# A change to a kernel

A Trainium2 kernel in raw Bass. Each change is traced through the code before it is run; then its result is given, and at the end why.

## The inputs

From the reference program:

~~~python
kernel_name = 'mk_prb_d1_jaxref_r8_8197c9'
_drawn_inputs = setup_inputs
def setup_inputs(seed: int=0):
    np.random.seed(seed)
    _w = jnp.asarray
    def _L0_attn_setup():
        import jax, jax.numpy as jnp
        import numpy as np
        D_MODEL = 256
        H = 16
        D_K = D_MODEL // H
        key = jax.random.key(seed)
        ks = jax.random.split(key, 9)
        b, n, d = (2, 256, D_MODEL)
        s = 1.0 / np.sqrt(d)
        return {'x': jax.random.normal(ks[0], (b, n, d), jnp.float32), 'Wq': jax.random.normal(ks[1], (d, d), jnp.float32) * s, 'bq': jax.random.normal(ks[2], (d,), jnp.float32) * 0.01, 'Wk': jax.random.normal(ks[3], (d, d), jnp.float32) * s, 'bk': jax.random.normal(ks[4], (d,), jnp.float32) * 0.01, 'Wv': jax.random.normal(ks[5], (d, d), jnp.float32) * s, 'bv': jax.random.normal(ks[6], (d,), jnp.float32) * 0.01, 'Wo': jax.random.normal(ks[7], (d, d), jnp.float32) * s, 'bo': jax.random.normal(ks[8], (d,), jnp.float32) * 0.01}
    _L0_attn_in = _L0_attn_setup()
    def _L0_ffn_setup():
        import jax, jax.numpy as jnp
        import numpy as np
        H = 256
        E = 16
        K = 4
        I = 176
        IS = 176 * 2
        B, S = (1, 128)
        key = jax.random.key(seed)
        ks = jax.random.split(key, 9)
        scale = 0.02
        return {'hidden_states': jax.random.normal(ks[0], (B, S, H), dtype=jnp.float32), 'gate_w': jax.random.normal(ks[1], (E, H), dtype=jnp.float32) * scale, 'w_gate': jax.random.normal(ks[2], (E, H, I), dtype=jnp.float32) * scale, 'w_up': jax.random.normal(ks[3], (E, H, I), dtype=jnp.float32) * scale, 'w_down': jax.random.normal(ks[4], (E, I, H), dtype=jnp.float32) * scale, 'sw_gate': jax.random.normal(ks[5], (H, IS), dtype=jnp.float32) * scale, 'sw_up': jax.random.normal(ks[6], (H, IS), dtype=jnp.float32) * scale, 'sw_down': jax.random.normal(ks[7], (IS, H), dtype=jnp.float32) * scale}
    _L0_ffn_in = _L0_ffn_setup()
    _d = {'L0_attn_x': _L0_attn_in['x'], 'L0_attn_Wq': _L0_attn_in['Wq'], 'L0_attn_bq': _L0_attn_in['bq'], 'L0_attn_Wk': _L0_attn_in['Wk'], 'L0_attn_bk': _L0_attn_in['bk'], 'L0_attn_Wv': _L0_attn_in['Wv'], 'L0_attn_bv': _L0_attn_in['bv'], 'L0_attn_Wo': _L0_attn_in['Wo'], 'L0_attn_bo': _L0_attn_in['bo'], 'L0_ffn_gate_w': _L0_ffn_in['gate_w'], 'L0_ffn_w_gate': _L0_ffn_in['w_gate'], 'L0_ffn_w_up': _L0_ffn_in['w_up'], 'L0_ffn_w_down': _L0_ffn_in['w_down'], 'L0_ffn_sw_gate': _L0_ffn_in['sw_gate'], 'L0_ffn_sw_up': _L0_ffn_in['sw_up'], 'L0_ffn_sw_down': _L0_ffn_in['sw_down']}
    _x0 = _d['L0_attn_x']
    _d['L0_attn_x'] = jax.random.normal(jax.random.fold_in(jax.random.key(seed), 1), (4, 1024, 256), dtype=_x0.dtype)
    del _x0
    return _d
def setup_inputs(seed=0):
    import zlib
    import numpy as np
    out = dict(_drawn_inputs(seed))
    spreads = {}
    factors = {'L0_attn_bq': 64.0,
     'L0_attn_bk': 64.0,
     'L0_attn_bv': 36.409,
     'L0_attn_bo': 39.848,
     'L0_ffn_gate_w': 8.0,
     'L0_ffn_w_gate': 8.0,
     'L0_ffn_w_up': 8.0,
     'L0_ffn_w_down': 7.998,
     'L0_ffn_sw_gate': 2.907,
     'L0_ffn_sw_up': 2.878,
     'L0_ffn_sw_down': 2.875,
     'L0_attn_Wq': 3.5,
     'L0_attn_Wk': 3.512,
     'L0_attn_Wv': 2.761}
    for name, (base, spread) in spreads.items():
        noise = np.random.default_rng([zlib.crc32(name.encode()), seed]).standard_normal(out[name].shape)
        drawn = base * np.exp(spread * noise) if base else spread * noise
        out[name] = jnp.asarray(drawn.astype(out[name].dtype))
    for name, factor in factors.items():
        out[name] = (out[name] * factor).astype(out[name].dtype)
    return out
~~~

## The kernel

This version passes the check below. Parts that the changes do not touch are left out, as marked.

~~~python
from contextlib import ExitStack
import concourse.bass as bass
from concourse import mybir
F32 = mybir.dt.float32
F16 = mybir.dt.float16
BF16 = mybir.dt.bfloat16
I32 = mybir.dt.int32
U32 = mybir.dt.uint32
ALU = mybir.AluOpType
ACT = mybir.ActivationFunctionType
AX = mybir.AxisListType
P = 128
# ... lines 13 to 17 left out
ONES = 1024.0
HALVES = 2
TERMS = 3
NB = 3
MASKED = -1e30
LN_EPS = 1e-5
def token_mixer_with_experts(nc, x, wq, bq, wk, bk, wv, bv, wo, bo,
                             gate_w, w_gate, w_up, w_down, sw_gate, sw_up, sw_down, out):
    B, N, D = x.shape
    T = B * N
    E, _, I = w_gate.shape
    SH = sw_gate.shape[1] // I
    EW = E + SH
    H, DK = 16, D // 16
    TOPK = 4
    HC = D // P
    IP = I // 2
    TT = T // P
    CH = 512
    NCH = T // CH
    TPC = CH // P
# ... lines 39 to 59 left out
    with keep:
        def alloc(ctx):
            def sb(name, shape, dt=F32):
                return ctx.enter_context(nc.sbuf_tensor(name, shape, dt))
            def ps(name, shape, dt=F32):
                return ctx.enter_context(nc.psum_tensor(name, shape, dt))
            def sem(name):
                return ctx.enter_context(nc.semaphore(name))
            return sb, ps, sem
        sb, _, sem = alloc(keep)
# ... lines 70 to 81 left out
        Qs = sb("Qs", [P, NB, 2, N], F16)
        Ks = sb("Ks", [P, NB, 2, N], F16)
        Vs = sb("Vs", [P, NB, KT * VW + 2 * DK])
        qk_in = [sem(f"qk_in{i}") for i in range(NB)]
        v_in = [sem(f"v_in{i}") for i in range(NB)]
# ... lines 87 to 92 left out
        s.D, s.T, s.E, s.I, s.SH, s.EW, s.H, s.DK = D, T, E, I, SH, EW, H, DK
        s.TOPK, s.HC, s.IP, s.TT, s.CH, s.NCH, s.TPC, s.HG = TOPK, HC, IP, TT, CH, NCH, TPC, HG
        s.NG, s.KT, s.QC, s.UT, s.RS, s.STK, s.STM = NG, KT, QC, UT, RS, STK, STM
        s.EARLY = NCH - 1
        s.VW, s.Qs, s.Ks, s.Vs, s.qk_in, s.v_in, s.acc_d = VW, Qs, Ks, Vs, qk_in, v_in, acc_d
# ... lines 98 to 102 left out
def wait_apart(eng, sem, value, passed):
    eng.wait_ge(sem, value)
    eng.sem_inc(passed, 1)
def load_keys_and_queries(sp, s, g):
    b, hg, buf = g // s.HG, g % s.HG, g % NB
    for e in range(2):
        for dst, src, blocks in ((s.Ks, s.k_d, ((0, 0), (1, 1), (2, 0))), (s.Qs, s.q_d, ((0, 0), (1, 0), (2, 1)))):
# ... lines 110 to 114 left out
def load_values(sp, s, g):
    b, hg, buf = g // s.HG, g % s.HG, g % NB
    sp.dma_start(s.Vs[:, buf, 0:s.KT * s.VW], s.v_d[b, hg]).then_inc(s.v_in[buf], 16)
def prepare(nc, s):
    D, E, HC, H, DK, TT, TPC, CH, NCH = s.D, s.E, s.HC, s.H, s.DK, s.TT, s.TPC, s.CH, s.NCH
    I, IP, HG, SH = s.I, s.IP, s.HG, s.SH
    MO = D // P
    assert SH == 2 and NCH % 2 == 0 and NCH >= 6 and s.QC == 2 and s.HG == 2 * MO
    with ExitStack() as ctx:
        sb, ps, sem = s.alloc(ctx)
# ... lines 125 to 127 left out
        gT32 = sb("gT32", [P, HC, E])
# ... lines 129 to 135 left out
        XR = sb("XR", [P, 2, TPC, 2, D], F16)
        XT = sb("XT", [P, 2, TPC, 2, HC, P], F16)
        st6 = sb("st6", [P, TPC, 6])
        mv = sb("mv", [P, TPC, 2])
        rv = sb("rv", [P, TPC])
        re_ = sb("re_", [P, TPC])
        rstd = sb("rstd", [P, TPC])
        nw = sb("nw", [P, 3, TPC])
        rfin = sb("rfin", [P, TPC])
        F = sb("F", [P, 2, CH])
        F2 = sb("F2", [P, 4, HALVES, CH], F16)
        V = sb("V", [P, HG * TPC * 4, DK + 1])
        Vg = V[:, :, :].rearrange("p (g j h) e -> p g j h e", g=HG, j=TPC)
        tp = [ps(f"tp{i}", [P, 2, 4 * P], F16) for i in range(2)]
        qk = [ps(f"qk{i}", [P, CH]) for i in range(2)]
        vp = [ps(f"vp{i}", [P, 2, D]) for i in range(2)]
        lg = ps("lg", [P, TPC, E])
        gt = ps("gt", [P, HC, E])
        sp_passed = sem("sp_passed"); dve_passed = sem("dve_passed")
        const_set = sem("const_set"); const_made = sem("const_made"); wo_clear = sem("wo_clear"); wo_in = sem("wo_in")
        gu_in = [sem(f"gu_in{i}") for i in range(SH)]; hi_made = sem("hi_made"); lo_made = sem("lo_made")
        w_in = sem("w_in"); w_scaled = sem("w_scaled"); b_in = sem("b_in"); w_hi = sem("w_hi"); w_lo = sem("w_lo"); v_ones = sem("v_ones"); k_ones = sem("k_ones"); half_made = sem("half_made"); b_scaled = sem("b_scaled")
        gt_done = sem("gt_done"); gt_out = sem("gt_out")
        x_in = [sem("x_in0"), sem("x_in1")]
        stats = sem("stats"); aggr = sem("aggr"); ve_done = sem("ve_done"); rv_done = sem("rv_done")
        rstd_done = sem("rstd_done"); nw_done = sem("nw_done"); xn_done = sem("xn_done"); xhi = sem("xhi"); xlo = sem("xlo")
        turned = sem("turned"); xt_done = sem("xt_done")
        qk_done = sem("qk_done"); f1_done = sem("f1_done"); f2_done = sem("f2_done"); v_done = sem("v_done"); v_out = sem("v_out")
        lg_done = sem("lg_done"); lg_out = sem("lg_out")
        xr_st = sem("xr_st"); xt_st = sem("xt_st"); qk_st = [sem(f"qk_st{i}") for i in range(4)]; v_st = sem("v_st")
        block = ctx.enter_context(nc.Block())
        def flat(w):
            return w.rearrange("p c n -> p (c n)")
        def over_steps(eng, step):
            for p in range(2):
                step(p, p, True, False)
            with eng.Fori(1, NCH // 2 - 1) as cc:
                for p in range(2):
                    step(cc * 2 + p, p, False, False)
            for p in range(2):
                step(NCH - 2 + p, p, False, True)
        def more(p, last):
            return not (last and p == 1)
        @block.sync
        def _(sp):
            for i, w in enumerate((s.wq, s.wk, s.wv)):
                sp.dma_start(w32[:, i], w.rearrange("(c p) n -> p c n", p=P)).then_inc(w_in, 16)
            sp.dma_start(g32[:, :], s.gate_w).then_inc(b_in, 16)
            for i, b in enumerate((s.bq, s.bk)):
                for hg in range(HG):
                    m, g = hg // 2, hg % 2
                    sp.dma_start(bqk[g * P // 2:(g + 1) * P // 2, i, m:m + 1],
                                 b.rearrange("(g j e r o) -> g e r j o", g=HG, j=2, e=2, o=1)[hg],
                                 allow_slow_non_contiguous=True).then_inc(b_in, 16)
            sp.dma_start(bvb[:, :], s.bv.rearrange("(a n) -> a n", a=1).broadcast_to([P, D])).then_inc(b_in, 16)
            sp.wait_ge(wo_clear, 1)
            for hg in range(HG):
                for h in range(4):
                    r = (4 * hg + h) * DK
                    sp.dma_start(s.woP[32 * h:32 * h + DK, hg, :], s.wo[r:r + DK, :]).then_inc(wo_in, 16)
            sp.dma_start(s.woP[DK:DK + 1, 0, :], s.bo.rearrange("(a n) -> a n", a=1)).then_inc(wo_in, 16)
            def store_rows(c, p):
                wait_apart(sp, xlo, TPC * (c + 1), sp_passed)
                sp.dma_start(s.xrow_d[bass.ds(c * CH, CH), :].rearrange("(j p) d -> p j d", p=P),
                             XR[:, p].rearrange("p j a d -> p j (a d)")).then_inc(xr_st, 16)
            def step(c, p, first, last):
                wait_apart(sp, xt_done, TPC * (c + 1), sp_passed)
                sp.dma_start(s.xcol_d[bass.ds(c * TPC, TPC)].rearrange("j p f -> p j f"),
                             XT[:, p].rearrange("p j a c t -> p j (a c t)")).then_inc(xt_st, 16)
                for i in range(4):
                    dst, m = (s.q_d, s.k_d)[i // MO], i % MO
                    b = c // 2 if isinstance(c, int) else (c - p) // 2
                    wait_apart(sp, f2_done, 4 * c + i + 1, sp_passed)
                    sp.dma_start(dst[bass.ds(b, 1), :, 2 * m:2 * m + 2, :, :, :, p * CH:(p + 1) * CH]
                                 .rearrange("o a g e r j t -> (o g e r j) a t"), F2[:, i]).then_inc(qk_st[i], 16)
                    if i == 0 and more(p, last):
                        store_rows(c + 1, 1 - p)
                wait_apart(sp, v_out, 2 * HG * (c + 1), sp_passed)
                b = c // 2 if isinstance(c, int) else (c - p) // 2
                w = TPC * s.VW
                sp.dma_start(s.v_d[bass.ds(b, 1), :, :, p * w:(p + 1) * w].rearrange("o g p x -> p (o g) x"),
                             V[:, :, :].rearrange("p (g x) e -> p g (x e)", g=HG)).then_inc(v_st, 16)
            store_rows(0, 0)
            over_steps(sp, step)
            sp.wait_ge(wo_in, 16 * (4 * HG + 1))
            sp.wait_ge(xr_st, 16 * NCH)
            sp.wait_ge(xt_st, 16 * NCH)
            for i in range(4):
                sp.wait_ge(qk_st[i], 16 * NCH)
            sp.wait_ge(v_st, 16 * NCH)
        @block.gpsimd
        def _(pool):
            def load_x(p, src):
                pool.dma_start(X[:, p], src.rearrange("(j p) d -> p j d", p=P)).then_inc(x_in[p], 16)
            def load_expert(n, g, u, d):
                pool.dma_start(gu[:, n, :, 0, :], g.rearrange("(c p) i -> p c i", p=P)).then_inc(gu_in[n], 16)
                pool.dma_start(gu[:, n, :, 1, :], u.rearrange("(c p) i -> p c i", p=P)).then_inc(gu_in[n], 16)
                pool.dma_start(dn[:, n], d.rearrange("(c p) n -> p c n", p=IP)).then_inc(gu_in[n], 16)
            for p in range(2):
                load_x(p, s.xf[p * CH:(p + 1) * CH, :])
            for t in (s.ident16, s.ident):
                pool.memset(t[:, :], 0.0)
            for t in (s.idh, s.maskq):
                pool.memset(t[:, :, :], 0.0)
            last = pool.memset(s.keepk[:, :], 3.0e38)
            last.then_inc(const_set, 1)
            pool.wait_ge(const_set, 1)
            for t in (s.ident16, s.ident):
                last = pool.affine_select(out=t[:, :], in_=t[:, :], compare_op=ALU.not_equal, fill=1.0, base=0,
                                          pattern=[[-1, P]], channel_multiplier=1)
            last.then_inc(const_made, 1)
            for n in range(SH):
                c = slice(n * I, (n + 1) * I)
                load_expert(n, s.sw_gate[:, c], s.sw_up[:, c], s.sw_down[c, :])
            pool.memset(V[:, :, DK:DK + 1], 1.0).then_inc(v_ones, 1)
# ... lines 251 to 258 stand in the diff
                    part = t[64 * e:64 * e + 64]
                    pool.affine_select(out=part, in_=part, compare_op=compare, fill=fill, base=0,
                                       pattern=[[64 * sign, 2], [-sign, P]], channel_multiplier=sign)\
                        .then_inc(half_made, 1)
                    halved[0] += 1
                    pool.wait_ge(half_made, halved[0])
            halved = [0]
            halves(s.idh, ALU.not_equal, 1.0, 1)
            halves(s.maskq, ALU.is_ge, MASKED, 1)
            pool.affine_select(out=s.keepk[:, :], in_=s.keepk[:, :], compare_op=ALU.is_ge, fill=0.0, base=0,
                               pattern=[[1, P]], channel_multiplier=-1).then_inc(const_made, 1)
            pool.wait_ge(const_made, 2)
            def step(c, p, first, last):
# ... lines 272 to 282 stand in the diff
            e = slice(e, e + 1) if isinstance(e, int) else bass.ds(e, 1)
            return ([one(s.gu_w[:, e, a]).rearrange("p c (a i) -> p c a i", a=2) for a in range(2)],
                    [one(s.dn_w[:, e, a]) for a in range(2)])
        @block.scalar
        def _(act):
            def root(c):
                act.wait_ge(rv_done, c + 1)
                act.activation(rstd[:, :], rv[:, :], ACT.Sqrt, scale=XS * XS).then_inc(rstd_done, 1)
            def rows_high(c, p):
                for j in range(TPC):
                    act.wait_ge(xn_done, TPC * c + j + 1)
                    if j == 0 and not (isinstance(c, int) and c < 2):
                        act.wait_ge(xr_st, 16 * (c - 1))
                    act.activation(XR[:, p, j, 0], XN[:, j], ACT.Copy).then_inc(xhi, 1)
            def columns(c, p):
                for j in range(TPC):
                    if j % 2 == 0:
                        act.wait_ge(turned, TPC * c + j + 2)
                    if j == 0 and not (isinstance(c, int) and c < 2):
                        act.wait_ge(xt_st, 16 * (c - 1))
                        act.wait_ge(v_done, 2 * (c - 1))
                    act.activation(XT[:, p, j].rearrange("p a c t -> p (a c t)"), tp[j // 2][:, j % 2],
                                   ACT.Copy).then_inc(xt_done, 1)
            def weights_high(e, n, loads):
                (gh, _), (dh, _) = expert_parts(e)
                act.wait_ge(gu_in[n], 48 * loads)
                act.activation(gh, gu[:, n], ACT.Copy, scale=WS).then_inc(hi_made, 1)
                act.activation(dh, dn[:, n], ACT.Copy, scale=WS).then_inc(hi_made, 1)
            def product(c, i):
                act.wait_ge(qk_done, 4 * c + i + 1)
                if i >= 2 or not (isinstance(c, int) and c == 0):
                    act.wait_ge(f2_done, 4 * c + i - 1)
                bias = bqk[:, i // 2, i % MO:i % MO + 1]
                act.activation(F[:, i % 2], qk[i % 2][:, :], ACT.Identity, scale=QS / (XS * WS), bias=bias)
                if not (isinstance(c, int) and c == 0):
                    act.wait_ge(qk_st[i], 16 * c)
# ... lines 319 to 329 stand in the diff
                act.activation(s.logits[:, bass.ds(c * TPC, TPC), :], lg[:, :, :], ACT.Copy,
                               scale=1.0 / (XS * WS)).then_inc(lg_out, 1)
                if more(p, last):
                    columns(c + 1, 1 - p)
                if isinstance(c, int) and c == 0:
                    for n in range(SH):
# ... lines 336 to 342 stand in the diff
                    to = F[:, i, h * D:(h + 1) * D].rearrange("p (g e r j) -> p e g r j", g=HG, e=2, j=2)
                    of = w32[:, i, h].rearrange("p (g j e r) -> p e g r j", g=HG, e=2, j=2)
                    for e in range(2):
                        act.activation(to[:, e], of[:, e], ACT.Copy, scale=WS).then_inc(w_scaled, 1)
            for i in range(2):
# ... lines 348 to 358 stand in the diff
            def newton(c, i, ins):
                ins.then_inc(nw_done, 1)
                dve.wait_ge(nw_done, 4 * c + i + 1)
            def variances(c, p):
                dve.wait_ge(x_in[p], (c // 2 + 1) * 16 if isinstance(c, int) else (c + 2 - p) * 8)
                for j in range(TPC):
                    dve.bn_stats(st6[:, j], X[:, p, j]).then_inc(stats, 1)
                if not (isinstance(c, int) and c == 0):
                    dve.wait_ge(xn_done, TPC * c)
                for j in range(TPC):
                    wait_apart(dve, stats, TPC * c + j + 1, dve_passed)
                    dve.bn_aggr(mv[:, j], st6[:, j]).then_inc(aggr, 1)
                dve.wait_ge(aggr, TPC * (c + 1))
                dve.tensor_scalar(re_[:, :], mv[:, :, 1], LN_EPS, None, ALU.add).then_inc(ve_done, 1)
                dve.wait_ge(ve_done, c + 1)
                dve.reciprocal(rv[:, :], re_[:, :]).then_inc(rv_done, 1)
            def normalise(c, p):
                dve.wait_ge(rstd_done, c + 1)
                newton(c, 0, dve.tensor_tensor(nw[:, 0], rstd[:, :], rstd[:, :], ALU.mult))
                newton(c, 1, dve.tensor_tensor(nw[:, 1], nw[:, 0], re_[:, :], ALU.mult))
                newton(c, 2, dve.tensor_scalar(nw[:, 2], nw[:, 1], -0.5 / (XS * XS), 1.5, ALU.mult, ALU.add))
                newton(c, 3, dve.tensor_tensor(rfin[:, :], rstd[:, :], nw[:, 2], ALU.mult))
                if not (isinstance(c, int) and c == 0):
                    dve.wait_ge(xlo, TPC * c)
# ... lines 383 to 385 left out
            def rows_low(c, p):
                for j in range(TPC):
                    dve.wait_ge(xhi, TPC * c + j + 1)
                    dve.tensor_tensor(XR[:, p, j, 1], XN[:, j], XR[:, p, j, 0], ALU.subtract).then_inc(xlo, 1)
            def low_half(c, i):
                dve.wait_ge(f1_done, 4 * c + i + 1)
                dve.tensor_tensor(F2[:, i, 1], F[:, i % 2], F2[:, i, 0], ALU.subtract).then_inc(f2_done, 1)
            def values(c, i):
                dve.wait_ge(v_done, 2 * c + i + 1)
                if i == 0 and not (isinstance(c, int) and c == 0):
                    dve.wait_ge(v_st, 16 * c)
                for g in range(HG):
                    gc = slice(4 * g * DK, 4 * (g + 1) * DK)
                    dve.scalar_tensor_tensor(
                        out=Vg[:, g, 2 * i:2 * i + 2, :, 0:DK],
                        in0=vp[i][:, :, gc].rearrange("p j (h e) -> p j h e", h=4), scalar=1.0 / (XS * WS),
                        in1=bvb[:, gc].rearrange("p (j h e) -> p j h e", j=1, h=4).broadcast_to([P, 2, 4, DK]),
                        op0=ALU.mult, op1=ALU.add).then_inc(v_out, 1)
            def weights_low(e, n, k):
                (gh, gl), (dh, dl) = expert_parts(e)
                dve.wait_ge(hi_made, 2 * k + 1)
                dve.scalar_tensor_tensor(out=gl, in0=gu[:, n], scalar=WS, in1=gh,
                                         op0=ALU.mult, op1=ALU.subtract).then_inc(lo_made, 1)
                dve.wait_ge(hi_made, 2 * k + 2)
                dve.scalar_tensor_tensor(out=dl, in0=dn[:, n], scalar=WS, in1=dh,
# ... lines 411 to 424 stand in the diff
                    for n in range(SH):
# ... lines 426 to 448 stand in the diff
            def turn(c, p):
                for j in range(TPC):
                    pe.wait_ge(xlo, TPC * c + j + 1)
                    if j == 0 and not (isinstance(c, int) and c == 0):
                        pe.wait_ge(xt_done, TPC * c)
                    for a in range(2):
                        for h in range(HC):
                            o = (a * HC + h) * P
                            last = pe.transpose(tp[j // 2][:, j % 2, o:o + P],
                                                XR[:, p, j, a, h * P:(h + 1) * P], s.ident16[:, :])
                    last.then_inc(turned, 1)
            def step(c, p, first, last):
                began = not (isinstance(c, int) and c == 0)
                pe.wait_ge(xt_done, TPC * (c + 1))
                for i in range(4):
                    w, m = i // MO, i % MO
                    if i >= 2 or began:
                        pe.wait_ge(f1_done, 4 * c + i - 1)
                    n = 0
                    for a, b in PASSES:
                        for h in range(HC):
                            x = pe.matmul(qk[i % 2][:, :], w16[:, w, a, h, m * P:(m + 1) * P],
# ... lines 471 to 476 stand in the diff
                    terms = [(a, b, h) for a in range(2) for b in range(2) for h in range(HC)]
                    for n, (a, b, h) in enumerate(terms):
                        x = pe.matmul(lg[:, j], XT[:, p, j, a, h], g16[:, b, h], start=n == 0,
# ... lines 480 to 487 stand in the diff
                        n = 0
                        for a, b in PASSES:
                            for h in range(HC):
                                x = pe.matmul(vp[i][:, j], XT[:, p, 2 * i + j, a, h], w16[:, 2, b, h],
# ... lines 492 to 503 stand in the diff
    TT, E, TOPK, UT, RS = s.TT, s.E, s.TOPK, s.UT, s.RS
    with ExitStack() as ctx:
        sb, ps, sem = s.alloc(ctx)
        mx = sb("mx", [P, TT])
        sh = sb("sh", [P, TT, E])
        ex = sb("ex", [P, TT, E])
        sm = sb("sm", [P, TT])
        rs = sb("rs", [P, TT])
        sc = sb("sc", [P, TT, E])
        top8 = sb("top8", [P, TT, 8])
        idx8 = sb("idx8", [P, TT, 8], U32)
        idxf = sb("idxf", [P, TT, TOPK])
        iota_e = sb("iota_e", [P, E])
        hot = sb("hot", [P, TOPK, TT, E])
        m2 = sb("m2", [P, 2, TT, E])
        chosen = sb("chosen", [P, TT, E], F16)
        tsum = sb("tsum", [P, TT])
        trec = sb("trec", [P, TT])
        tri = sb("tri", [P, P], F16)
        ones = sb("ones", [P, P], F16)
        zero = sb("zero", [P, TT])
        csum = sb("csum", [P, E, TT])
        exc = sb("exc", [P, E, TT])
        total_i = sb("total_i", [P, E], I32)
# ... lines 528 to 549 left out
        const = sem("r_const"); step = sem("r_step"); expd = sem("r_exp"); mm = sem("r_mm")
        routed = sem("routed"); zeroed = sem("zeroed"); c0 = sem("r_c0")
# ... lines 552 to 658 left out
def attention_and_experts(nc, s):
    D, N, B, H, DK, HG, NG, KT, QC, CH, TT = s.D, s.N, s.B, s.H, s.DK, s.HG, s.NG, s.KT, s.QC, s.CH, s.TT
    STK, STM, VW = s.STK, s.STM, s.VW
    E, SH, I, IP, HC, UT, TOPK, T = s.E, s.SH, s.I, s.IP, s.HC, s.UT, s.TOPK, s.T
    Qs, Ks, Vs, qk_in, v_in = s.Qs, s.Ks, s.Vs, s.qk_in, s.v_in
    assert N == 2 * CH and HG == 4 and QC == 2
    with ExitStack() as ctx:
        sb, ps, sem = s.alloc(ctx)
# ... lines 667 to 679 left out
        XG = sb("XG", [P, GB, 2, HC, P], F16)
        XC = sb("XC", [P, 2, 2, HC, P], F16)
# ... lines 682 to 694 left out
        turn = ps("turn", [P, CH])
        outs = ps("outs", [P, 2, D])
        mxp = smp[0:4 * KT, 0, 0:P]
        xp = turn[:, 0:2 * P].bitcast(F16)
        hp = turn[0:IP, 2 * P:4 * P]
# ... lines 700 to 702 left out
        last_tiles = [stp[:, 0, 0:D], stp[:, 1, 0:D], gup[:, 0:D], turn[:, 0:D]]
# ... lines 704 to 711 left out
        ST = TT - KT
# ... lines 713 to 727 left out
        STEPS = [(q, t, max(0, t * P - q * CH)) for q in range(QC) for t in range((q + 1) * CH // P)]
        NST = len(STEPS)
        DIAG = [st for st, (q, t, _) in enumerate(STEPS) if t * P >= q * CH]
        SCP = []
        for st, (_, _, q0) in enumerate(STEPS):
            SCP += [(st, (0, 1))] if CH - q0 <= CH // 2 else [(st, (0,)), (st, (1,))]
        assert len(SCP) == SLOTS and MP == TURN
        LAST = [max(n for n, x in enumerate(SCP) if x[0] == st) for st in range(NST)]
        def values_at(n):
            return [st for st in range(NST) if LAST[st] + 1 == n]
# ... lines 738 to 750 left out
        def fixed_work(g, n):
            st, pairs = SCP[n]
            w = CH - STEPS[st][2]
# ... lines 754 to 757 left out
        def spread_units():
# ... lines 759 to 764 left out
            first, second, i, used = {}, {}, 0, 0
            for k, x in enumerate(every):
                used += fixed_work(*x)
                for _ in range(2):
                    if i < len(halves) and used + cost[i] / 2 <= per_slot * (k + 1) and x not in (first, second)[halves[i][0]]:
                        (first, second)[halves[i][0]][x] = halves[i][1]
# ... lines 771 to 773 left out
            return first, second
# ... lines 775 to 789 left out
        a_const = sem("a_const")
        smax_done = sem("smax_done"); red_done = sem("red_done"); rmax_done = sem("rmax_done")
        mT_done = sem("mT_done"); nm_a = sem("nm_a"); nm_done = sem("nm_done"); nm_in = sem("nm_in")
        st_done = sem("st_done"); exp_done = sem("exp_done"); pv_done = sem("pv_done"); oe_done = sem("oe_done")
        sums_in = sem("sums_in"); rec_done = sem("rec_done"); rec_st = sem("rec_st"); rb_in = sem("rb_in")
        ot_done = sem("ot_done"); wo_done = sem("wo_done"); ya_done = sem("ya_done")
        scattered = sem("scattered"); sl_in = sem("sl_in")
        xg_in = [sem(f"xg_in{i}") for i in range(GB)]
        xc_in = [sem("xc_in0"), sem("xc_in1")]; xs_in = [sem("xs_in0"), sem("xs_in1")]
        sel_made = sem("sel_made"); floored = sem("floored"); inverted = sem("inverted"); spread = sem("spread")
        late_in = [sem(f"late_in{i}") for i in range(GB)]
        we_in = [sem("we_in0"), sem("we_in1")]; whi_done = sem("whi_done"); wlo_done = sem("wlo_done")
        xp_done = sem("xp_done"); xc_done = sem("xc_done"); gu_done = sem("gu_done"); th_done = sem("th_done")
        sg_done = sem("sg_done"); hf_done = sem("hf_done"); hT_done = sem("hT_done"); hh_done = sem("hh_done"); hl_done = sem("hl_done")
        y_done = sem("y_done"); yo_done = sem("yo_done"); added = [sem("added0"), sem("added1")]; merged = sem("merged"); cleared = sem("cleared"); masked = sem("masked")
        out_st = [sem(f"out_st{i}") for i in range(YB)]
# ... lines 806 to 867 left out
        def _(sp):
            def send_max(g):
                sp.wait_ge(nm_done, g + 1)
                for e in range(2):
                    for a in range(2):
                        row = 64 * e + STK + a
                        sp.dma_start(Qs[row:row + 1, g % NB].rearrange("o j (t q) -> o (j t) q", q=P),
# ... lines 875 to 959 left out
        def _(pe):
# ... lines 961 to 967 left out
            def max_piece(g, m, banks, reduced):
                j, blocks = MAXP[m]
                buf = g % NB
                if m == 0:
                    pe.wait_ge(qk_in[buf], 16 * QK_LOADS * (g // NB + 1))
# ... lines 973 to 976 left out
                for i, (t, k0, w, col) in enumerate(blocks):
                    for e in range(2):
                        rows = slice(64 * e, 64 * e + STK)
                        last = pe.matmul(banks[:, e, col:col + w], Qs[rows, buf, j, t * P:(t + 1) * P],
                                         Ks[rows, buf, j, k0:k0 + w], start=i == 0, stop=k0 + w <= t * P,
# ... lines 982 to 989 left out
            def score_piece(g, n):
                st, pairs = SCP[n]
                q, t, q0 = STEPS[st]
                w = CH - q0
                buf = g % NB
# ... lines 995 to 998 left out
                for i, j in enumerate(pairs):
                    for e in range(2):
                        rows = slice(64 * e, 64 * e + STM)
                        last = pe.matmul(stp[:, e, i * w:(i + 1) * w], Ks[rows, buf, j, t * P:(t + 1) * P],
# ... lines 1003 to 1005 left out
            def values(g, st):
                q, t, q0 = STEPS[st]
                w = CH - q0
                buf = g % NB
                if st == 0:
                    pe.wait_ge(v_in[buf], 16 * (g // NB + 1))
                if t == 0 and g + q:
                    pe.wait_ge(oe_done, QC * g + q)
                if st in DIAG:
                    pe.wait_ge(masked, len(DIAG) * g + DIAG.index(st) + 1)
                else:
                    pe.wait_ge(exp_done, SLOTS * g + LAST[st] + 1)
                for h in range(4):
                    o = t * VW + h * (DK + 1)
                    last = pe.matmul(pvp[32 * h:32 * h + 32, q0:CH], Vs[:, buf, o:o + 2 * DK],
                                     probs[:, st % PB, h * w:(h + 1) * w], start=t == 0,
# ... lines 1022 to 1066 left out
            def gate_up(v):
# ... lines 1068 to 1070 left out
                if u is not None:
# ... lines 1072 to 1077 left out
                    columns = XC[:, x % 2] if x < ST else XG[:, x - ST]
                else:
# ... lines 1080 to 1083 left out
                    columns = XC[:, x % 2]
                e = expert_of(v)
                n = 0
                for a, b in PASSES:
                    for h in range(HC):
                        last = pe.matmul(gup[:, 0:2 * I], columns[:, a, h], weights_of(s.gu_w, e, b, h, slice(0, 2 * I)),
# ... lines 1090 to 1125 left out
            for g in range(NG):
                for n in range(SLOTS):
# ... lines 1128 to 1153 left out
                    for st in values_at(n):
                        values(g, st)
# ... lines 1156 to 1169 left out
        def _(dve):
# ... lines 1171 to 1181 left out
            def send_to_rows(g):
                p = g % 2
                dve.wait_ge(mT_done, g + 1)
                dve.tensor_scalar(nm[:, p, 0], mxp, -1.0 / ONES, None, ALU.mult).then_inc(nm_a, 1)
                dve.wait_ge(nm_a, g + 1)
                dve.scalar_tensor_tensor(out=nm[:, p, 1], in0=mxp, scalar=-1.0 / ONES, in1=nm[:, p, 0], op0=ALU.mult,
# ... lines 1188 to 1254 left out
            def mask_probs(g, st):
                w = CH - STEPS[st][2]
                block = probs[:, st % PB, 0:4 * w].rearrange("p (h w) -> p h w", h=4)[:, :, 0:P]
                dve.wait_ge(exp_done, SLOTS * g + LAST[st] + 1)
                dve.tensor_tensor(block, block, s.keepk[:, :].rearrange("p (h k) -> p h k", h=1).broadcast_to([P, 4, P]),
                                  ALU.min).then_inc(masked, 1)
            def weights_low(e, part):
                dve.wait_ge(whi_done, 2 * e + part + 1)
                of, to = ((gu_stage[e % 2], s.gu_w[:, s.EARLY + e].rearrange("p b c (a i) -> p b c a i", a=2)),
                          (dn_stage[e % 2], s.dn_w[:, s.EARLY + e]))[part]
                dve.scalar_tensor_tensor(out=to[:, 1], in0=of, scalar=WS, in1=to[:, 0], op0=ALU.mult,
                                         op1=ALU.subtract).then_inc(wlo_done, 1)
            def after_second(v):
                u = shared_of(v - 1) if v else None
                if u is not None and u % SH == SH - 1:
                    shared_out(u // SH)
            dve.wait_ge(a_const, 1)
            for m in range(MP):
                reduce_piece(0, m, (smp, stp)[m % 2])
            close_max(0)
            send_to_rows(0)
            for g in range(NG):
                for n in range(SLOTS):
                    a, z = FIRST.get((g, n)), SECOND.get((g, n))
                    if a is not None and z is not None:
                        low_part(z)
                        after_second(z)
                    if n < TURN and g + 1 < NG:
                        reduce_piece(g + 1, n, smp)
                        if n == TURN - 1:
                            close_max(g + 1)
                    if n == TURN and g + 1 < NG:
# ... lines 1287 to 1300 stand in the diff
                    if n == RECIPS and g:
                        reciprocals(g - 1)
                    if n == FINISH and g:
                        normalise(g - 1)
                    if n == OUT0:
                        if g == NG - 1:
                            invert(0)
                        out_chunk(g, 0)
                    if g == NG - 1 and n == SPREAD:
                        normalise_last(0)
                    if n == 0 and g:
                        out_chunk(g - 1, 1)
            invert(1)
            out_chunk(NG - 1, 1)
            shared_out(TT - 1)
            normalise_last(1)
            for i in range(KT // 2):
                dve.wait_ge(wo_done, TT - KT // 2 + i + 1)
                with_shared(KT // 2 + i, last_tiles[i])
        @block.scalar
        def _(act):
            def exps(g, n):
                st, pairs = SCP[n]
                w = CH - STEPS[st][2]
                act.wait_ge(st_done, SLOTS * g + n + 1)
                if n != LAST[st] or len(pairs) == 2:
                    if NST * g + st >= PB:
                        act.wait_ge(pv_done, NST * g + st - PB + 1)
                if len(pairs) == 2:
                    to = probs[:, st % PB, 0:4 * w].rearrange("p (j e w) -> p e j w", j=2, e=2)
                    of = stp[:, :, 0:2 * w].rearrange("p e (j w) -> p e j w", j=2)
                else:
                    j = pairs[0]
                    to = probs[:, st % PB, 2 * j * w:(2 * j + 2) * w].rearrange("p (e w) -> p e w", e=2)
# ... lines 1335 to 1352 left out
            def columns(r):
                act.wait_ge(xp_done, r + 1)
                act.wait_ge(gu_done, SU + r - 1)
                act.activation(XC[:, r % 2].rearrange("p a c t -> p (a c t)"), xp, ACT.Copy).then_inc(xc_done, 1)
# ... lines 1357 to 1370 left out
            for g in range(NG):
                for n in range(SLOTS):
# ... lines 1373 to 1376 left out
                    if a is not None:
                        if SU <= a + 1 < SU + UT:
                            columns(a + 1 - SU)
# ... lines 1380 to 1405 left out
~~~

## The check

Each version is built for the chip and then run in the instruction-level simulator with its race detector on. The run must end, and the outputs must be finite and agree with the reference within bounds. A version can fail by a data race, a semaphore race, a deadlock, NaN or inf, wrong values, a read of memory that it has not written, or a refusal by the build. The simulator fills memory that was never written with NaN and refuses most reads of bytes that still belong to an earlier tile. The race detector takes semaphore waits and drains, with what follows from them, as order. Queue order serves between TensorE's matmuls and transposes, except in the row-tile case below; on another engine it does not order a compute instruction's write after an earlier compute instruction's read, whatever the distance. It also counts as data races, when nothing orders them, two engines on one PSUM bank and 32-partition quadrant, reads included; two matmuls from different row tiles of one tiling mode into one bank and quadrant; and two Pool instructions in which different Q7 cores both read or both write the same 16 partitions, the cores being counted from each operand's start partition. A wait on an engine's compute instruction covers its earlier compute instructions. Most reads of SBUF or PSUM bytes last written under another tensor's name are refused, padding included.

## Change 1, to the kernel above

~~~diff
--- before.py
+++ after.py
@@ -251,8 +251,6 @@
             pool.memset(s.woP[:, :, :], 0.0).then_inc(wo_clear, 1)
             for b in range(NB):
                 pool.memset(s.Vs[:, b, s.KT * s.VW:], 0.0)
-            pool.memset(s.Ks[:, :, :, :], ONES).then_inc(k_ones, 1)
-            pool.wait_ge(k_ones, 1)
             pool.wait_ge(const_made, 1)
             def halves(t, compare, fill, sign):
                 for e in range(2):
@@ -272,11 +270,14 @@
                 if not last:
                     pool.wait_ge(xn_done, TPC * (c + 1))
                     load_x(p, s.xf[bass.ds((c + 2) * CH, CH), :])
+                if first or last:
+                    for b in range(p, NB, 2):
+                        pool.memset(s.Ks[:, b, 0 if first else 1], ONES).then_inc(k_ones, 1)
                 if more(p, last):
                     pool.wait_ge(lo_made, 2 * (c + 1))
                     load_expert(p, *(w[bass.ds(c, 1)].rearrange("o r c -> (o r) c") for w in (s.w_gate, s.w_up, s.w_down)))
             over_steps(pool, step)
-            pool.wait_ge(k_ones, 1)
+            pool.wait_ge(k_ones, 2 * NB)
         def one(t):
             return t.rearrange("p o c n -> p (o c) n")
         def expert_parts(e):
@@ -319,11 +320,10 @@
                 act.activation(F2[:, i, 0], qk[i % 2][:, :], ACT.Identity, scale=QS / (XS * WS),
                                bias=bias).then_inc(f1_done, 1)
             def step(c, p, first, last):
+                if more(p, last):
+                    rows_high(c + 1, 1 - p)
                 product(c, 0)
                 product(c, 1)
-                if more(p, last):
-                    root(c + 1)
-                    rows_high(c + 1, 1 - p)
                 product(c, 2)
                 product(c, 3)
                 act.wait_ge(lg_done, c + 1)
@@ -336,7 +336,8 @@
                         weights_high(E + n, n, 1)
                 else:
                     weights_high(c - 1, 1 - p, (c - p) // 2 + 1 + p)
-            root(0)
+                if not last:
+                    root(c + 2)
             act.wait_ge(w_in, 48)
             for i in range(2):
                 for h in range(HC):
@@ -348,11 +349,13 @@
                 act.wait_ge(w_scaled, 2 * HC * (i + 1))
                 act.activation(flat(w16[:, i, 0]), F[:, i], ACT.Copy).then_inc(w_hi, 1)
             act.activation(w16[:, 2, 0], w32[:, 2], ACT.Copy, scale=WS).then_inc(w_hi, 1)
+            root(0)
+            rows_high(0, 0)
+            columns(0, 0)
+            root(1)
             act.wait_ge(gt_out, 1)
             act.activation(g16[:, 0], gT32[:, :, :], ACT.Copy, scale=WS).then_inc(w_hi, 1)
             act.wait_ge(b_scaled, 1)
-            rows_high(0, 0)
-            columns(0, 0)
             over_steps(act, step)
         @block.vector
         def _(dve):
@@ -411,14 +414,10 @@
                                          op0=ALU.mult, op1=ALU.subtract).then_inc(lo_made, 1)
             def step(c, p, first, last):
                 if more(p, last):
-                    variances(c + 1, 1 - p)
-                low_half(c, 0)
-                low_half(c, 1)
-                if more(p, last):
                     normalise(c + 1, 1 - p)
                     rows_low(c + 1, 1 - p)
-                low_half(c, 2)
-                low_half(c, 3)
+                for i in range(4):
+                    low_half(c, i)
                 values(c, 0)
                 values(c, 1)
                 if isinstance(c, int) and c == 0:
@@ -426,23 +425,26 @@
                         weights_low(E + n, n, n)
                 else:
                     weights_low(c - 1, 1 - p, c + 1)
+                if not last:
+                    variances(c + 2, p)
             variances(0, 0)
             normalise(0, 0)
-            dve.wait_ge(gt_done, 1)
-            dve.tensor_copy(gT32[:, :, :], gt[:, :, :]).then_inc(gt_out, 1)
+            rows_low(0, 0)
             for i in range(2):
                 dve.wait_ge(w_hi, i + 1)
                 dve.tensor_tensor(flat(w16[:, i, 1]), F[:, i], flat(w16[:, i, 0]), ALU.subtract).then_inc(w_lo, 1)
             dve.wait_ge(w_hi, 3)
             dve.scalar_tensor_tensor(out=w16[:, 2, 1], in0=w32[:, 2], scalar=WS, in1=w16[:, 2, 0],
                                      op0=ALU.mult, op1=ALU.subtract).then_inc(w_lo, 1)
+            variances(1, 1)
+            dve.wait_ge(gt_done, 1)
+            dve.tensor_copy(gT32[:, :, :], gt[:, :, :]).then_inc(gt_out, 1)
             dve.wait_ge(w_hi, 4)
             dve.scalar_tensor_tensor(out=g16[:, 1], in0=gT32[:, :, :], scalar=WS, in1=g16[:, 0],
                                      op0=ALU.mult, op1=ALU.subtract).then_inc(w_lo, 1)
             dve.wait_ge(b_in, 16 * (2 * HG + 2))
             dve.tensor_scalar(bqk[:, :, :], bqk[:, :, :], QS, None, ALU.mult).then_inc(b_scaled, 1)
             dve.wait_ge(v_ones, 1)
-            rows_low(0, 0)
             over_steps(dve, step)
         @block.tensor
         def _(pe):
@@ -471,6 +473,8 @@
                                           XT[:, p, :, b, h], start=n == 0, stop=n == 2 * 3 - 1)
                             n += 1
                     x.then_inc(qk_done, 1)
+                if more(p, last):
+                    turn(c + 1, 1 - p)
                 if began:
                     pe.wait_ge(lg_out, c)
                 for j in range(TPC):
@@ -480,8 +484,6 @@
                                       stop=n == len(terms) - 1)
                 x.then_inc(lg_done, 1)
                 for i in range(2):
-                    if i == 1 and more(p, last):
-                        turn(c + 1, 1 - p)
                     if began:
                         pe.wait_ge(v_out, 2 * HG * c)
                     for j in range(2):
@@ -492,12 +494,12 @@
                                               start=n == 0, stop=n == 2 * 3 - 1)
                                 n += 1
                     x.then_inc(v_done, 1)
+            pe.wait_ge(const_made, 1)
+            turn(0, 0)
             pe.wait_ge(b_in, 16 * (2 * HG + 2))
-            pe.wait_ge(const_made, 1)
             for c in range(HC):
                 last = pe.transpose(gt[:, c], g32[:, c * P:(c + 1) * P], s.ident[0:E, 0:E])
             last.then_inc(gt_done, 1)
-            turn(0, 0)
             pe.wait_ge(w_lo, 4)
             over_steps(pe, step)
 def route(nc, s):
@@ -1287,14 +1289,14 @@
                         send_to_rows(g + 1)
                     if project_at(g, n) is not None:
                         attention_out(*project_at(g, n))
+                    for st in DIAG:
+                        if LAST[st] == n:
+                            mask_probs(g, st)
                     if a is not None:
                         silu_times_up(a)
                     elif z is not None:
                         low_part(z)
                         after_second(z)
-                    for st in DIAG:
-                        if LAST[st] == n:
-                            mask_probs(g, st)
                     for half in range(2):
                         if weights_at(g, n - 1, half) is not None:
                             weights_low(weights_at(g, n - 1, half), half)
~~~

### Trace

1. The hunks.
- Pool prologue: the whole-`Ks` memset and its `k_ones` wait are removed.
- Pool step: memsets of `Ks[:, b, 0 or 1]` in the first and last steps; the final wait becomes `k_ones >= 2 * NB`.
- ACT step: `rows_high(c + 1)` moves to the top; `root(c + 1)` becomes `root(c + 2)` at the end.
- ACT prologue: `root(0)` moves behind the three `w_hi` copies, followed by `rows_high(0, 0)`, `columns(0, 0)`, `root(1)`. Touches `rstd`, `XR`, `XT`, `tp`.
- DVE step: `normalise` and `rows_low` come first; `variances(c + 2, p)` comes last. Touches `mv`, `re_`, `rv`, `XN`, `X`.
- DVE prologue: `rows_low(0, 0)` moves up, `variances(1, 1)` is added, the `gt` copy moves down.
- PE: `turn(c + 1)` moves before the `lg` matmuls; `turn(0, 0)` moves before the `gt` transposes.
- Attention DVE: `mask_probs` moves ahead of `silu_times_up` and `low_part`.

2. Constants: T = 4096, NCH = 8, TPC = 4, HG = 4, MO = 2, NB = 3. Steps run c = 0..7; `last` holds for c = 6 and 7; `more` is false only for c = 7.

3. `Ks` memsets. c = 0 writes b = 0, 2 at j = 0; c = 1 writes b = 1 at j = 0; c = 6 writes b = 0, 2 at j = 1; c = 7 writes b = 1 at j = 1. Six disjoint regions cover `Ks`, with six increments, matching `wait_ge(k_ones, 2 * NB)` = 6. Do the memsets race each other? Each starts at partition 0 over 128 partitions, so every Q7 core keeps its own 16 partitions, and the bytes differ. Could an early `Ks` load meet the late memsets? No printed line of `prepare` on the SP queue loads `Ks`; the call of `load_keys_and_queries` is left out. The removed wait stood before `halves`, which touches `idh` and `maskq`. Their memsets stay covered by `pool.wait_ge(const_set, 1)`.

4. Counts. `variances` runs for 0, 1, then c + 2 = 2..7: eight calls in order. `root` runs likewise. `normalise`, `rows_high`, `rows_low`, `turn` and `columns` run for 0, then 1..7. The `x_in[p]` wait in the loop with argument c + 2 = 4, p = 0 is (4 + 2) * 8 = 48: the third load on parity 0 (chunks 0, 2, 4). For argument 7, p = 1 it is (7 + 2 - 1) * 8 = 64, the fourth load. For the int argument 3 it is 32. Pool's load of chunk c + 2 needs only `xn_done >= TPC * (c + 1)`, reached one step earlier.

5. Prologue: is there a cycle? ACT waits `w_in`, writes `F`, raises `w_hi` to 3, then `root(0)` waits `rv_done >= 1`. DVE `variances(0)` needs only `x_in[0]`. Then `normalise(0)` takes `rstd_done` 1, ACT `rows_high(0)` takes `xn_done` 1..4, DVE `rows_low(0)` raises `xlo` to 4, PE `turn(0)` raises `turned`, and ACT runs `columns(0)`. DVE passes `w_hi` 1..3 and runs `variances(1)`, whose `x_in[1] >= 16` and `xn_done >= 4` are met; ACT runs `root(1)`. PE raises `gt_done` after `b_in >= 160`, then `gt_out`, `w_hi` 4, `w_lo` 4 and `b_scaled` follow. The chain is linear.

6. Step c: is there a cycle? DVE `normalise(c + 1)` needs `rstd_done >= c + 2`, given by the root at the end of ACT step c - 1. That root needs `rv_done >= c + 2` from the end of DVE step c - 1. ACT `rows_high(c + 1)` waits `xr_st >= 16c`. Store c - 1 is issued in SP step c - 2. Store c + 1 is issued in SP step c after `xlo >= 4(c + 2)`, which follows this ACT wait, so 16c is a full count or is overshot only by store c.

7. Can store c fill that count early? SP waits `xlo >= 4(c + 1)` for store c, in SP step c - 1. ACT's earlier wait, `xr_st >= 16(c - 1)` in `rows_high(c)`, precedes that `xlo` value, so stores up to c - 2 are complete. Store c - 1 may still be in flight when store c is issued unless something orders it. Store c also follows SP's wait `f2_done >= 4(c - 1) + 1`, and `xt_done >= 4c`. The Trainium skill, "DMA: Bandwidth & Descriptors", warns that two DMAs in flight on one semaphore can fill a count early.

8. Follow it with numbers. The wait `xr_st >= 16` sits in `rows_high(2)` at the top of ACT step 1. Store 0 is issued in the SP prologue. Store 1 is issued in SP step 0 after `xlo >= 8` and `f2_done >= 1`. No wait on `xr_st` by any engine precedes either condition: `rows_high(0)` and `rows_high(1)` skip it with `c < 2`. Both stores are issued before or beside ACT step 1. In the passing code the positions are similar: store 1 in SP step 0, `rows_high(2)` in ACT step 1, with no earlier `xr_st` wait. The values 16(c - 1) and the SP lines are unchanged, and that order passed, so the exposure is not introduced by this diff. `store_rows` keeps its `wait_apart`. The risk remains possible.

9. `rstd`: root(c + 2) overwrites what `normalise(c + 1)` read. It waits `rv_done >= c + 3`, from the reciprocal of `variances(c + 2)`, later on DVE, and a wait covers earlier instructions. For `rv`: `variances(c + 2)` writes after `normalise(c + 1)` waited `rstd_done >= c + 2`, which covers root(c + 1)'s read. In the prologue `variances(1)` follows `normalise(0)`.

10. `re_` and `mv` on DVE. `variances(k)` waits `xn_done >= TPC * k` before `bn_aggr`, covering `normalise(k - 1)`'s reads of `mv`; `newton` waits cover the read of `re_`. `st6` writes follow `aggr >= TPC * k` from the previous call. `normalise(c + 1)` reads the `mv` of chunk c + 1, written at the end of step c - 1, so the values match. Its `XN` write follows `xlo >= TPC * (c + 1)`.

11. `F`: `product(0, 0)` overwrites `F[:, 0]`, read by the DVE `w_lo` subtraction. It waits `qk_done >= 1`, after PE's `w_lo >= 4`.

12. `XR` and `tp`. `rows_high(c + 1)` overwrites the parity read by `turn(c - 1)`; ACT waited on `turned` in `columns(c - 1)` earlier. `turn(c + 1)` writes `tp` after `xt_done >= TPC * (c + 1)`. Each `tp[i]` is 2 × 512 × 2 = 2048 bytes, one bank; `columns` waits `turned >= TPC * c + j + 2` before reading a bank, so PE has left it.

13. `XT`. `columns(c + 1)` writes parity 1 - p after `v_done >= 2c`, covering PE reads of step c - 1, and after `xt_st >= 16c`. The store of `XT` c is issued at the top of SP step c after `xt_done >= 4(c + 1)`; those lines stand as before. PE in step c needs `xlo` of c + 1, which DVE gives first, then `lg_out >= c` and `v_out >= 8c` from the previous step. DVE `values(c)` needs PE's `v_done`, which needs nothing from later ACT work. ACT `weights_high` needs Pool's load, which waits `lo_made >= 2c` from an earlier step.

14. `turn(0, 0)` reads `ident16` after `const_made >= 1`, and `xlo` per tile.

15. `mask_probs(g, st)` waits `exp_done >= SLOTS * g + n + 1`. Could `exps(g, n)` sit behind ACT or PE work that needs `silu_times_up(a)` or `low_part(z)` of the same slot? The ACT and PE slot orders are left out. The printed waits of `exps` are `st_done` and an older `pv_done` only.

16. No certain fault is found. The riskiest new access is root(c + 2) overwriting `rstd`, closed by `act.wait_ge(rv_done, c + 1)`. The shared `xr_st` count of step 8 is a possible semaphore race whose lines predate the change, and the slot order of step 15 rests on unprinted lines. The forecast is a pass.

Verdict before the run: it passes the check (chance of passing: 70 in 100).

### Result

The version failed with a semaphore race.

~~~text
SemaphoreRace: Activation (I-699) waits for semaphore $147 xr_st >= 16, which can be met by SP (I-85) (incremented it to 16) and also by SP (I-94) (incremented it to 32): on hardware the wait may pass after either.
~~~

## Trying a fix

Activation's wait `xr_st >= 16` is `rows_high(2, 0)` in step 1, guarding `XR[:, 0]` against store 0. SP's increment to 16 is store 0; its increment to 32 is store 1, issued in step 0. Step 8 named this pair but cleared the change. The moved `rows_high(c + 1, 1 - p)` now runs before `product(1, 1)`, whose `qk_st[1] >= 16` belongs to a store queued behind store 1, likely what settled both increments before. Part of each store could fill 16. One semaphore per parity keeps store 1 out of the count, since store c then follows `rows_high(c)`'s wait, and the new order stays. `xt_st` shares one count the same way, so it is split too.

~~~diff
--- before.py
+++ after.py
@@ -163,5 +163,5 @@
         qk_done = sem("qk_done"); f1_done = sem("f1_done"); f2_done = sem("f2_done"); v_done = sem("v_done"); v_out = sem("v_out")
         lg_done = sem("lg_done"); lg_out = sem("lg_out")
-        xr_st = sem("xr_st"); xt_st = sem("xt_st"); qk_st = [sem(f"qk_st{i}") for i in range(4)]; v_st = sem("v_st")
+        xr_st = [sem(f"xr_st{i}") for i in range(2)]; xt_st = [sem(f"xt_st{i}") for i in range(2)]; qk_st = [sem(f"qk_st{i}") for i in range(4)]; v_st = sem("v_st")
         block = ctx.enter_context(nc.Block())
         def flat(w):
@@ -198,9 +198,9 @@
                 wait_apart(sp, xlo, TPC * (c + 1), sp_passed)
                 sp.dma_start(s.xrow_d[bass.ds(c * CH, CH), :].rearrange("(j p) d -> p j d", p=P),
-                             XR[:, p].rearrange("p j a d -> p j (a d)")).then_inc(xr_st, 16)
+                             XR[:, p].rearrange("p j a d -> p j (a d)")).then_inc(xr_st[p], 16)
             def step(c, p, first, last):
                 wait_apart(sp, xt_done, TPC * (c + 1), sp_passed)
                 sp.dma_start(s.xcol_d[bass.ds(c * TPC, TPC)].rearrange("j p f -> p j f"),
-                             XT[:, p].rearrange("p j a c t -> p j (a c t)")).then_inc(xt_st, 16)
+                             XT[:, p].rearrange("p j a c t -> p j (a c t)")).then_inc(xt_st[p], 16)
                 for i in range(4):
                     dst, m = (s.q_d, s.k_d)[i // MO], i % MO
@@ -219,6 +219,7 @@
             over_steps(sp, step)
             sp.wait_ge(wo_in, 16 * (4 * HG + 1))
-            sp.wait_ge(xr_st, 16 * NCH)
-            sp.wait_ge(xt_st, 16 * NCH)
+            for i in range(2):
+                sp.wait_ge(xr_st[i], 8 * NCH)
+                sp.wait_ge(xt_st[i], 8 * NCH)
             for i in range(4):
                 sp.wait_ge(qk_st[i], 16 * NCH)
@@ -294,5 +295,5 @@
                     act.wait_ge(xn_done, TPC * c + j + 1)
                     if j == 0 and not (isinstance(c, int) and c < 2):
-                        act.wait_ge(xr_st, 16 * (c - 1))
+                        act.wait_ge(xr_st[p], (c - p) * 8)
                     act.activation(XR[:, p, j, 0], XN[:, j], ACT.Copy).then_inc(xhi, 1)
             def columns(c, p):
@@ -301,5 +302,5 @@
                         act.wait_ge(turned, TPC * c + j + 2)
                     if j == 0 and not (isinstance(c, int) and c < 2):
-                        act.wait_ge(xt_st, 16 * (c - 1))
+                        act.wait_ge(xt_st[p], (c - p) * 8)
                         act.wait_ge(v_done, 2 * (c - 1))
                     act.activation(XT[:, p, j].rearrange("p a c t -> p (a c t)"), tp[j // 2][:, j % 2],
~~~

For chunk c of parity p, `(c - p) * 8` is 16 per earlier store of that parity: 16 for c = 2 and 3, 48 for c = 7. The next store on that semaphore needs `xlo` or `xt_done` of chunk c, which follow the wait. Each ends at 64 = `8 * NCH`. Two semaphores more is a small addition, though their total is not printed. A fault hidden behind the first, in the late `Ks` memsets or left-out attention lines, remains possible. Chance of passing: 84 in 100.

The patched version passed the check.

The run confirms that the two parity-split counts together pass the check; the patched version was not run on a chip. The patch cures the fault: a wait now counts only finished stores of its own slot. It gives up no part of the change and adds no transfer order, at the price of two semaphores. The `xt_st` split was not run alone, so the need for it is not proven. The protection before the change is inferred and marked "likely".

## Why change 1 failed

The Trainium skill, "DMA: Bandwidth & Descriptors", advises one semaphore per in-flight slot, since engines finish independently. By the check's rule, where earlier waits have not already settled the count, an uncounted DMA increment is safe only when ordered after the wait or after the increments that the wait counted.

What likely protected the unchanged line was `act.wait_ge(qk_st[i], 16 * c)` in `product`, which preceded it at c = 1.

A chip can be harmed: eight engines finishing both stores fill the count while others still read `XR[:, 0]` (not run).

The trace in hindsight. Step 8 found the wait, the two stores and the count, then dismissed them: "In the passing code the positions are similar" and "that order passed, so the exposure is not introduced by this diff". It looked only for an earlier `xr_st` wait, and it did not list the waits that `rows_high` leaves behind when it moves to the top of the step. The printed `product` holds such a wait, skipped at c = 0 and active at c = 1.

Step 7's "stores up to c - 2 are complete" presumes that the earlier `xr_st` wait is unambiguous, which fails at the value 16. Step 16 called the race one "whose lines predate the change"; its position does not. The "riskiest new access" that step 16 named, `rstd`, is not the one that the run reports; the moved `xr_st` wait is. The chunk counts of step 4 and the `rstd` order of step 9 hold, and the patched version passed without touching them.

To carry over. When a wait on a DMA semaphore shared by several transfers moves earlier on its engine, list the waits that used to precede it, those on other DMAs and those skipped on the first trips included. If the waits that still precede it do not already settle the count, and an increment that the wait does not count is then ordered neither after the wait nor after the increments that it counts, the count is ambiguous even though the line is unchanged.
